# A change to a kernel

A Trainium2 kernel in Tile. Each change is traced through the code before it is run; then its result is given, and at the end why.

## The inputs

From the reference program:

~~~python
kernel_name = 'mk_decoder_postln_d2_seqx_r8_e5da28'
~~~

The reference program's inputs, by name, type and shape:

~~~text
x: float32 [4, 512, 128]
ctx_1024: float32 [4, 154, 128]
mask_BxS2_ik1: int32 [4, 154]
L0_attn_qkv_weight: float32 [384, 128]
L0_attn_qkv_weight_mask: float32 [384, 128]
L0_attn_out_weight: float32 [128, 128]
L0_attn_out_weight_mask: float32 [128, 128]
L0_attn_out_bias: float32 [128]
L0_attn_out_bias_mask: float32 [128]
L0_xattn_ln1_g: float32 [128]
L0_xattn_ln1_b: float32 [128]
L0_xattn_ln2_g: float32 [128]
L0_xattn_ln2_b: float32 [128]
L0_xattn_Wq: float32 [128, 1024]
L0_xattn_Wkv: float32 [128, 2048]
L0_xattn_Wo: float32 [1024, 128]
L0_ffn_router_w: float32 [16, 128]
L0_ffn_router_bias: float32 [16]
L0_ffn_up_proj: float32 [16, 128, 64]
L0_ffn_gate_proj: float32 [16, 128, 64]
L0_ffn_down_proj: float32 [16, 64, 128]
L0_ffn_sh_gate: float32 [128, 128]
L0_ffn_sh_up: float32 [128, 128]
L0_ffn_sh_down: float32 [128, 128]
L1_attn_Wq: float32 [128, 1024]
L1_attn_Wk: float32 [128, 1024]
L1_attn_Wv: float32 [128, 1024]
L1_attn_Wbeta: float32 [128, 16]
L1_attn_b_beta: float32 [16]
L1_attn_Wout: float32 [1024, 128]
L1_xattn_Wx: float32 [128, 128]
L1_xattn_bx: float32 [128]
L1_xattn_Wy: float32 [128, 128]
L1_xattn_by: float32 [128]
L1_xattn_Wv: float32 [128, 128]
L1_xattn_bv: float32 [128]
L1_ffn_Wr: float32 [8, 128]
L1_ffn_W1: float32 [8, 128, 512]
L1_ffn_b1: float32 [8, 512]
L1_ffn_Wo: float32 [512, 128]
L1_ffn_bo: float32 [128]
L1_ffn_gamma: float32 [128]
L1_ffn_beta: float32 [128]
~~~

## The kernel

This version passes the check below. Parts that the changes do not touch are left out, as marked.

~~~python
import itertools
import math
from contextlib import ExitStack
import concourse.bass as bass
import concourse.tile as tile
from concourse import mybir
from concourse._compat import with_exitstack
from concourse.masks import make_identity
F32 = mybir.dt.float32
F32R = mybir.dt.float32r
BF16 = mybir.dt.bfloat16
I32 = mybir.dt.int32
AF = mybir.ActivationFunctionType
ALU = mybir.AluOpType
AX = mybir.AxisListType
PSUM = bass.MemoryType.PSUM
P = 128
B = 4
T = 512
NT = T // P
S2 = 154
NC = B * S2
H = 16
KV = T + S2
KC = KV // 6
HC = S2 // 2
class _Skew:
    def __init__(self):
        self.now, self.due = 0, {}
    def later(self, steps, fn):
        self.due.setdefault(self.now + steps, []).append(fn)
    def step(self):
        self.now += 1
        for fn in self.due.pop(self.now, []):
            fn()
    def drain(self):
        while self.due:
            self.step()
@with_exitstack
def decoder_kernel(ctx: ExitStack, tc: tile.TileContext, a: dict, out: bass.AP):
    nc = tc.nc
    mm = nc.tensor.matmul
    const = ctx.enter_context(tc.tile_pool(name="const", bufs=1))
    res = ctx.enter_context(tc.tile_pool(name="res", bufs=1))
    small = ctx.enter_context(tc.tile_pool(name="small", bufs=4))
    def load(name, shape, src=None, pool=const, tag=None):
        t = pool.tile(shape, F32, tag=tag or name, name=name)
        nc.sync.dma_start(out=t, in_=a[name] if src is None else src)
        return t
    def load_row(name, n, pool=const):
        return load(name, [P, n], a[name].partition_broadcast(P), pool)
    def load_chunks(name, c, pool, tag=None):
        return load(name, [P, c, P], a[name].rearrange("(c p) d -> p c d", p=P), pool, tag)
    X = []
    for b in range(B):
        t = res.tile([P, NT, P], F32, tag=f"x{b}", name=f"x_in{b}")
        nc.sync.dma_start(
            out=t, in_=a["x"][b * T : (b + 1) * T, :].rearrange("(n p) d -> p n d", p=P)
        )
        X.append(t)
        if b == 0:
            s2_weights, s1_stack = ExitStack(), ExitStack()
            w2p = s2_weights.enter_context(tc.tile_pool(name="w2", bufs=1, side="right", reuse_waits="tile"))
# ... lines 64 to 71 stand in the diff
    nc.sync.dma_start(
        out=ctx_sb[:, 0:4, :], in_=a["ctx"][0 : 4 * P, :].rearrange("(n p) d -> p n d", p=P)
    )
    CR = NC - 4 * P
    nc.sync.dma_start(out=ctx_sb[0:CR, 4, :], in_=a["ctx"][4 * P : NC, :])
    ln1_g, ln1_b, ln2_g, ln2_b = (load(n, [P, 1]) for n in ("ln1_g", "ln1_b", "ln2_g", "ln2_b"))
    x_wq = load("x_wq", [P, 1024], pool=w2p)
    x_wk = load("x_wk", [P, 1024], a["x_wkv"][:, 0:1024], w2p)
    x_wv = load("x_wv", [P, 1024], a["x_wkv"][:, 1024:2048], w2p)
    x_wo = load_chunks("x_wo", 8, w2p)
    router_w = load("router_w", [P, 16], pool=w2p)
    router_b = load_row("router_b", 16, w2p)
    sh_gate = load("sh_gate", [P, P], pool=w2p)
    sh_up = load("sh_up", [P, P], pool=w2p)
    sh_down = load("sh_down", [P, P], pool=w2p)
    d_wb = load("d_wb", [P, H])
    d_bb = load_row("d_bb", H)
# ... lines 89 to 94 left out
    mhalf = const.tile([P, H], F32, tag="mhalf", name="mhalf")
    nc.gpsimd.memset(mhalf, -0.5)
    phalf = const.tile([P, H], F32, tag="phalf", name="phalf")
# ... lines 98 to 122 left out
    def norm_stats(src, n, eps, rows=P):
        st = small.tile([P, NT, 6], F32, tag="ln_st", name="ln_st")
        mv = small.tile([P, NT, 2], F32, tag="ln_mv", name="ln_mv")
# ... lines 126 to 129 left out
        ve = small.tile([P, NT], F32, tag="ln_ve", name="ln_ve")
        nc.gpsimd.tensor_scalar(ve[:rows, :n], mv[:rows, :n, 1], eps, None, ALU.add)
# ... lines 132 to 140 left out
    def layer_norm(dst, src, n, eps, rows=P):
        steps = norm_stats(src, n, eps, rows)
# ... lines 143 to 149 left out
        for _ in range(wait):
            yield
        apply(dst)
    def copy(dst, src):
        nc.sync.dma_start(out=dst.bitcast(I32), in_=src.bitcast(I32))
    def run(*gens):
        for g in gens:
            for _ in g:
                pass
    def transposed(psb, pool, x, k, bufs=None):
# ... lines 160 to 169 left out
    def split(pool, x, name, bufs=None, tag=None):
# ... lines 171 to 173 left out
        nc.vector.tensor_tensor(lo, x, hi, ALU.subtract)
# ... lines 175 to 177 left out
        mm(dst, ah, bh, start=True, stop=False)
        mm(dst, ah, bl, start=False, stop=False)
        mm(dst, al, bh, start=False, stop=True)
    s12 = ExitStack()
    w12 = s12.enter_context(tc.tile_pool(name="w12", bufs=1, side="right", reuse_waits="tile"))
    ctxT = const.tile([P, NC], F32, tag="ctxT", name="ctxT")
    ctxnT = w12.tile([P, NC], F32, tag="ctxnT", name="ctxnT")
    spare, ends, lns, kvs = [], [], {}, {}
    def bank(shape, name):
        return spare[0].tile(shape, F32, tag=spare[1], name=name)
    def step_ends():
        ends[:] = [x for x in ends if next(x, ends) is not ends]
    def context(dst):
        for k0, k1 in ((0, 4 * P), (4 * P, NC)):
# ... lines 192 to 201 left out
            else:
                nc.vector.tensor_scalar(dst[:, k0:k1], pc, ln1_g, ln1_b, ALU.mult, ALU.add)
# ... lines 204 to 207 left out
    def normed(b):
        ln = w12.tile([P, NT, P], F32, tag="ln", name=f"s2_ln{b}")
        lns[b] = ln
        yield from norm_steps(ln, X[b])
    def latents(b):
        ln = lns.pop(b)
        kv = w12.tile([P, KV], F32, tag="kv", name=f"s2_kv{b}")
# ... lines 215 to 219 left out
        nc.vector.tensor_scalar(
            kv[:, 0:T], pl.rearrange("p n t -> p (n t)"), ln2_g, ln2_b, ALU.mult, ALU.add
        )
        yield
        kvs[b] = split(w12, kv, f"s2kv{b}", tag="kv2")
        yield
    s23 = ExitStack()
# ... lines 227 to 236 stand in the diff
        def gated(dst, m, wt):
            nc.vector.scalar_tensor_tensor(dst, m, 0.0, wt, ALU.is_gt, ALU.mult)
        wg = s1_in.tile([P, 3 * P], F32, tag="wg", name="wg")
        sel = {}
        def select(g):
            for name, us in (("kh", (0, 2)), ("kl", (1,)), ("qh", (0, 1)), ("ql", (2,))):
                f = s1_in.tile([P, 4, 4, 8], F32, tag="self", name=f"self_{name}{g}", bufs=2)
# ... lines 244 to 246 left out
                        out=f[:, :, u, :], in_=f[:, :, u, :], pattern=[[-8, 4], [-1, 8]],
                        compare_op=ALU.not_equal, fill=1.0, base=-32 * g, channel_multiplier=1,
                    )
                t = s1_in.tile([P, P], F32R, tag=f"sel_{name}{g}", name=f"sel_{name}{g}")
                nc.scalar.copy(t, f.rearrange("p j u d -> p (j u d)"))
                sel[name, g] = t
        ones = s1_in.tile([P, 1], F32, tag="ones", name="ones")
# ... lines 254 to 266 stand in the diff
            for u in range(2):
                nc.gpsimd.affine_select(
                    out=r32[:, :, u], in_=r32[:, :, u], pattern=[[-32, 4]],
                    compare_op=ALU.not_equal, fill=1.0, base=-24 - u, channel_multiplier=1,
                )
# ... lines 272 to 289 stand in the diff
            px = bank([P, NT, P], f"s1_px{b}")
            for i in range(NT):
                nc.tensor.transpose(px[:, i, :], X[b][:, i, :], ident)
            yield
            xh = w.tile([P, T], F32R, tag="xh", name=f"s1_xh{b}")
            xl = w.tile([P, T], F32R, tag="xl", name=f"s1_xl{b}")
            nc.scalar.copy(xh, px.rearrange("p n t -> p (n t)"))
            yield
            nc.vector.tensor_tensor(xl, px.rearrange("p n t -> p (n t)"), xh, ALU.subtract)
            yield
            for i, n in enumerate("kq"):
# ... lines 301 to 309 left out
                nc.vector.scalar_tensor_tensor(l, pq, f, h, ALU.mult, ALU.subtract)
                qk[b, n] = h, l
                yield
            pv = bank([P, NT, P], f"s1_pv{b}")
            for i in range(NT):
                mm3(
                    pv[:, i, :], tuple(t[:, i * P : (i + 1) * P] for t in (xh, xl)),
# ... lines 317 to 327 stand in the diff
            for n, dst in (("k", Ks), ("q", Qs)):
                ps = bank([P, T], f"s1_s{n}{k}")
                mm(ps, sel[n + "h", g], qk[b, n][0], start=True, stop=False)
                mm(ps, sel[n + "l", g], qk[b, n][1], start=False, stop=True)
                yield
                t = w.tile([P, T], F32R, tag=f"{n}s", name=f"s1_{n}s{k}", bufs=3)
                if n == "k":
                    nc.scalar.activation(t, ps, AF.Identity, bias=ones)
                else:
                    nc.scalar.copy(t, ps)
                dst[k] = t
                yield
                yield
        def maxima():
# ... lines 342 to 353 stand in the diff
        def top(k, nm):
            mp = NM[k % 2]
            nc.vector.tensor_copy(mp[:, :, :, 24], nm)
# ... lines 357 to 363 stand in the diff
                    start=True, stop=True,
# ... lines 365 to 464 stand in the diff
                tt = slice(2 * i, 2 * i + 2)
                nc.vector.tensor_tensor(y[:, tt, :], pr, X[b][:, tt, :], ALU.add)
# ... lines 467 to 495 stand in the diff
            next(first)
        gated(wg, qkv_m, qkv_w)
        wg2 = split(s1_in, wg, "wg2")
        select(0)
        ones_rows()
        run(first, stack(0))
        gated(wo, out_m, out_w)
        gated(gb, out_bm, out_b)
        zeros(0)
        select(1)
        x_w2 = []
        for t, n in ((x_wq, "xq"), (x_wk, "xk"), (x_wv, "xv")):
            hi, lo = (
                w12.tile([P, 1024], F32R, tag=f"{n}_{i}", name=f"{n}_{i}") for i in "hl"
            )
            nc.scalar.copy(hi, t)
# ... lines 512 to 532 stand in the diff
            if k % 4 == 1 and k // 4 + 1 < B:
                steps.append(project(k // 4 + 1))
            elif k in (3, 10):
                steps.append(context(ctxT if k == 3 else ctxnT))
                steps.append(iter(range(6)))
            elif k == 11:
                steps.append(latents(0))
                steps.append(iter(range(9)))
            else:
                steps.append(iter(range(12)))
            if k == 6:
                ends.append(normed_context())
            if k == 8:
                ends.append(normed(0))
# ... lines 547 to 555 stand in the diff
            return tuple(
                w.tile([P, 2, n], F32R, tag=k, name=f"s2_{k}{p}") for k, n in (("KN", KV), ("QN", T))
            )
        kqn = [kq_tiles(0)]
        KA, QA = [], []
        for i in range(5):
# ... lines 562 to 565 left out
        VS, VL = [], []
        for i in range(2):
            t = w.tile([KC, 6, 2, 3, 64], F32R, tag=f"VS{i}", name=f"s2_VS{i}")
            nc.gpsimd.memset(t[:, :, :, 1, :].bitcast(F32), 1.0)
            VS.append(t)
# ... lines 571 to 575 left out
        spare[:] = psa, "a"
        def keys(p):
            b, m = p // 8, p % 8
            kv2 = kvs[b]
            cols = slice(m * P, (m + 1) * P)
            KN, QN = kqn.pop() if kqn else kq_tiles(p)
            for i in range(2):
                ks = slice(i * HK, min(KV, (i + 1) * HK))
# ... lines 584 to 588 left out
                nc.vector.tensor_tensor(KN[:, 1, ks], pk, KN[:, 0, ks], ALU.subtract)
                yield
            for u in range(2):
                r, ka = slice(64 * u, 64 * u + 64), KA[(2 * p + u) % 5]
# ... lines 593 to 604 left out
            nc.vector.scalar_tensor_tensor(
                QN[:, 1, :], pq, 0.125, QN[:, 0, :], ALU.mult, ALU.subtract
            )
            for u in range(2):
                r, qa = slice(64 * u, 64 * u + 64), QA[(2 * p + u) % 5]
# ... lines 610 to 618 left out
        def vals(p):
# ... lines 620 to 622 left out
            vc = slice(m * P, (m + 2) * P)
            for c2 in range(3):
                pv = bank([KC, 2, 4, 64], f"s2_pv{p}_{c2}")
                for i in range(2):
                    c = 2 * c2 + i
                    mm3(
                        pv[:, i].rearrange("p h d -> p (h d)"),
# ... lines 630 to 633 left out
                pvv = pv.rearrange("p i (r u) d -> p (i r) u d", u=2)
                cr = slice(4 * c2, 4 * c2 + 4)
                vh = VS[g].rearrange("p c r x d -> p (c r) x d")[:, cr, 0:3:2, :]
                nc.scalar.copy(vh, pvv)
                yield
                nc.vector.tensor_tensor(
                    VL[g].rearrange("p c r x d -> p (c r) x d")[:, cr, 0:3:2, :], pvv, vh, ALU.subtract
                )
                yield
        def maxima(p):
            m2 = small.tile([P, NT, 2, 2], F32, tag="m2", name=f"s2_m2{p}")
            for u in range(2):
                ka, qa = KA[(2 * p + u) % 5], QA[(2 * p + u) % 5]
                for qt in range(NT):
                    for i in range(2):
                        ks = slice(i * HK, min(KV, (i + 1) * HK))
                        at, tag = (psc, "c") if p == 0 and qt % 2 else (psm, "m")
                        sm = at.tile(
                            [P, ks.stop - ks.start], F32, tag=tag, name=f"s2_sm{p}_{u}{qt}{i}"
                        )
                        mm(
                            sm, qa[:, 0, qt * P : (qt + 1) * P], ka[:, 0, ks],
                            start=True, stop=True,
                        )
                        nc.vector.tensor_reduce(m2[:, qt, u, i : i + 1], sm, AX.X, ALU.max)
                        yield
            nm = small.tile([P, NT, 2], F32, tag="nm", name=f"s2_nm{p}")
            nc.vector.tensor_reduce(nm, m2, AX.X, ALU.max, negate=True)
            mb = small.tile([P, NT, 2, 2], BF16, tag="mb", name=f"s2_mb{p}")
            nc.vector.tensor_copy(mb[:, :, :, 0], nm)
            nc.vector.tensor_tensor(mb[:, :, :, 1], nm, mb[:, :, :, 0], ALU.subtract)
            yield
            yield
            pm = psm.tile([4, NT, P], F32, tag="m", name=f"s2_pm{p}")
            for qt in range(NT):
                mm(
                    pm[:, qt, :], mb[:, qt].rearrange("p u i -> p (u i)"), ident_b,
                    start=True, stop=True,
                )
            yield
            if p == 0:
# ... lines 675 to 681 stand in the diff
        late_e, late_h, late_l, acc = [], [], [], {}
        def weights(h, c2):
            n_ = f"{h}_{c2}"
            ka, qa = KA[h % 5], QA[h % 5]
            tag = ("x_wq", "x_wk", "x_wv")[(3 * h + c2) % 3]
            e = w2p.tile([KC, 2, T], F32, tag=tag, name=f"s2_e{n_}")
            for i in range(2):
                c = 2 * c2 + i
                ks = slice(c * KC, (c + 1) * KC)
                ps = psa.tile([KC, T], F32, tag="a", name=f"s2_st{n_}{i}")
                mm(ps, ka[:, 0, ks], qa[:, 0, :], start=True, stop=False)
                mm(ps, ka[0:66, 1, ks], qa[0:66, 1, :], start=False, stop=True)
                nc.scalar.activation(e[:, i, :], ps, AF.Exp)
                yield
            late_e.append((h, c2, e))
        def parts():
            h, c2, e = late_e.pop(0)
            el = w.tile([KC, 2, T], F32R, tag="el", name=f"s2_el{h}_{c2}", bufs=3)
            eh = w.tile([KC, 2, T], F32R, tag="eh", name=f"s2_eh{h}_{c2}", bufs=3)
            nc.scalar.copy(eh, e)
            nc.gpsimd.tensor_tensor(el, e, eh, ALU.subtract)
            late_h.append((h, c2, eh, 3 * h + c2))
            late_l.append((h, c2, el, 3 * h + c2))
        def operand(h):
            g, j = (h // 4) % 2, h % 4
            c0 = 64 * (j % 2)
            return tuple(
                t.rearrange("p c r x d -> p c r (x d)")[:, :, j // 2, c0 : c0 + P]
                for t in (VS[g], VL[g])
            )
        def values_h():
            h, c2, eh, _ = late_h.pop(0)
            if c2 == 0:
                acc[h] = psc.tile([P, T], F32, tag="c", name=f"s2_acc{h}")
            vs, vl = operand(h)
            for i in range(2):
                c = 2 * c2 + i
                mm(acc[h], vs[:, c], eh[:, i, :], start=(c == 0), stop=False)
                mm(acc[h], vl[:, c], eh[:, i, :], start=False, stop=False)
        def values_l():
            h, c2, el, _ = late_l.pop(0)
            vs, vl = operand(h)
            for i in range(2):
                c = 2 * c2 + i
                mm(acc[h], vs[:, c], el[:, i, :], start=False, stop=(c == 5))
            if c2 == 2:
                ends.append(finish(h))
        def finish(h):
            p = h // 2
            b, m = p // 8, p % 8
            lo, hi = slice(0, 64), slice(64, 128)
            if h % 2 == 0:
                outs[p] = w12.tile([P, T], F32, tag="oT", name=f"s2_oT{p}", bufs=4), w12.tile(
                    [P, T], F32, tag="rT", name=f"s2_rT{p}", bufs=2
                )
                r, s = lo, hi
            else:
                r, s = hi, lo
            a_ = acc.pop(h)
            o, rT = outs[p]
            nc.scalar.copy(rT[r], a_[s])
            yield
            nc.scalar.copy(o[r], a_[r])
            if h % 2 == 0:
                return
            for i in range(8):
                yield
                c = slice(i * 64, (i + 1) * 64)
                nc.vector.reciprocal(rT[:, c], rT[:, c])
            nc.gpsimd.tensor_tensor(o, o, rT, ALU.mult)
        def outcome(p):
            b, m = p // 8, p % 8
            if m == 1:
                ys[b] = w12.tile([P, NT, P], F32, tag="y", name=f"s2_y{b}")
            for i in range(2):
                pr = bank([P, 2, P], f"s2_pr{p}_{i}")
                for qt in range(2 * i, 2 * i + 2):
                    for j in range(2):
                        mm(
                            pr[:, qt % 2, :], outs[p - 1 + j][0][:, qt * P : (qt + 1) * P],
# ... lines 762 to 766 left out
                old = X[b][:, 2 * i : 2 * i + 2, :] if m == 1 else y
                nc.vector.tensor_tensor(y, pr, old, ALU.add)
                yield
            if m == 7:
                ends.append(norm_steps(X[b], ys[b]))
        def slot(s, tops, other, w_=None):
            next(other, None)
            if w_:
                next(w_)
            next(tops, None)
            if late_e:
                parts()
            if late_l and late_l[0][3] <= s - 3:
                values_l()
            next(tops, None)
            next(other, None)
            step_ends()
            if w_:
                next(w_)
                next(w_, None)
            next(tops, None)
            if late_h and late_h[0][3] <= s - 2:
                values_h()
# ... lines 790 to 806 stand in the diff
        NP_ = 8 * B
        with tc.manual_schedule():
            run(keys(0))
# ... lines 810 to 817 stand in the diff
                tops = maxima(p + 1) if p + 1 < NP_ else iter(())
                steps = [keys(p + 2) if p + 2 < NP_ else iter(range(9))]
                if p % 2 == 0:
                    steps.append(vals(p + 2) if p + 2 < NP_ else iter(range(9)))
                else:
                    b = p // 8 + 1
                    if p % 8 == 3 and b < B:
                        ends.append(normed(b))
                    if p % 8 == 5 and b < B:
                        steps.append(latents(b))
                    else:
                        steps.append(iter(range(3)))
                    steps.append(outcome(p - 2) if 2 < p < NP_ else iter(range(6)))
                other = itertools.chain(other, *steps)
                for k in range(6):
                    slot(6 * p + k, tops, other, weights(2 * p + k // 3, k % 3) if p < NP_ else None)
                run(tops)
    last = itertools.chain(other, outcome(NP_ - 1), iter(step_all, None))
    up_w = load("up_w", [P, 1024], pool=w2p, tag="x_wq")
    gate_w = load("gate_w", [P, 1024], pool=w2p, tag="x_wk")
    down_w = load_chunks("down_w", 8, w2p, tag="x_wv")
    s4_split, s4_right = ExitStack(), ExitStack()
    w4s = s4_split.enter_context(tc.tile_pool(name="w4s", bufs=1, reuse_waits="tile"))
    units = [(g, c) for g in range(2) for c in range(NT)]
    pre, delta, d4 = {}, {}, {}
    def own(kind, n, turns, shape, dtype=F32, k=""):
        i = n % turns
        early = i == 0 and kind != "qT" or i == 1 and kind in ("x", "kT")
        return d4["r" if early else "w"].tile(
            shape, dtype, tag=f"{kind}{k}{i}", name=f"s4_{kind}{n}_{k}", bufs=1
        )
    def rows(n, w, name, turns):
        dst = pre[n][name] = own(name, n, turns, [P, 8, 2, P])
        for m2 in range(4):
            pt = d4["bank"](f"s4_pt{n}", [P, 2, 2, P])
            for u in range(2):
                cols = slice((2 * m2 + u) * P, (2 * m2 + u + 1) * P)
# ... lines 855 to 857 left out
    def tokens4(n):
        g, c = units[n]
        px = d4["bank"](f"s4_px{n}", [P, 2, P])
        for i in range(2):
            nc.tensor.transpose(px[:, i, :], X[2 * g + i][:, c, :], ident)
# ... lines 863 to 866 left out
        nc.vector.tensor_tensor(lo, px, hi, ALU.subtract)
        pre[n] = {"x": (hi, lo)}
        yield 0
    def keys4(n):
# ... lines 871 to 873 left out
        u_["al"] = al = d4["d"].tile([2, H, 4, 32, 32], F32, tag="al", name=f"s4_ald{n}")
        u_["AD"] = AD = own("AD", n, 2, [P, 2, 2, 8, 64])
        pb = d4["bank"](f"s4_pb{n}", [P, 2, H])
# ... lines 877 to 901 left out
        sm = small.tile([P, 2, H], F32, tag="sm", name=f"s4_sm{n}", bufs=3)
# ... lines 903 to 947 left out
    def substitute(n, split):
        al = w2p.tile([P, 32, 32], F32, tag="x_wq", name=f"s4_al{n}")
        nc.sync.dma_start(out=al, in_=pre[n]["al"].rearrange("k h i s t -> (k h i) s t"))
        t = w2p.tile([P, 32, 32], F32, tag="x_wk", name=f"s4_t{n}")
# ... lines 952 to 955 left out
        for j in range(31):
            m = min(j + 1, split)
            for eng, e, c0, c1 in ((nc.gpsimd, "p", m, j + 1), (nc.vector, "v", 0, m)):
                if c0 == c1:
                    continue
                pr = d4["r"].tile([P, 256], F32, tag=f"pr{e}", name=f"s4_tp{n}_{j}{e}", bufs=1)
                pv = pr[:, 0 : (31 - j) * (c1 - c0)].rearrange("p (c i) -> p c i", c=c1 - c0)
# ... lines 963 to 972 left out
    with ExitStack() as st:
        w = st.enter_context(tc.tile_pool(name="s3_w", bufs=1, reuse_waits="tile"))
# ... lines 975 to 980 left out
        def bank3(shape, name):
            return psc.tile(shape, F32, tag="c", name=name)
# ... lines 983 to 1094 left out
        def outcome(b):
            hid = [hids.pop((b, c)) for c in range(9)]
            y = w.tile([P, NT, P], F32, tag="y", name=f"s3_y{b}")
            pr = psb.tile([P, NT, P], F32, tag="b", name=f"s3_pr{b}")
# ... lines 1099 to 1143 left out
        for _ in tokens(0):
# ... lines 1145 to 1156 left out
        for b in range(B):
            now[0] = b
            if b == 2:
# ... lines 1160 to 1162 left out
                d4["r"] = s4_right.enter_context(tc.tile_pool(name="s4_r", bufs=1, side="right", reuse_waits="tile"))
                d4["d"] = s4_right.enter_context(
                    tc.tile_pool(name="s4_d", bufs=2, space=bass.MemoryType.DRAM)
# ... lines 1166 to 1185 left out
        def at(tag, shape, name, dtype=F32, pool=None):
# ... lines 1187 to 1227 left out
        d5["some"] = some = small.tile([P, B], F32, tag="some", name="some", bufs=1)
# ... lines 1229 to 1241 left out
    def second_parts():
        def at(tag, shape, name, dtype=F32):
# ... lines 1244 to 1253 left out
        for i in range(2):
            pv = d4["bank"](f"s5_pv{i}", [HC, 4, P])
# ... lines 1256 to 1269 left out
    def attend(b):
        px = columns(b, "s5_px")
        yield
        xt, qT, sm, eT, y = (d5[n] for n in ("xt", "qT", "sm", "eT", "y"))
# ... lines 1274 to 1282 left out
        nm = small.tile([P, NT], F32, tag="nm5", name=f"s5_nm{b}")
# ... lines 1284 to 1317 left out
        nc.vector.tensor_scalar(tot, sums, d5["some"][:, b : b + 1], None, ALU.mult)
# ... lines 1319 to 1388 left out
    with ExitStack() as st:
        w = st.enter_context(tc.tile_pool(name="s4_w", bufs=2, reuse_waits="tile"))
        wk = st.enter_context(tc.tile_pool(name="s4", bufs=2, reuse_waits="tile"))
        psb = st.enter_context(tc.tile_pool(name="s4_b", bufs=8, space=PSUM, reuse_waits="tile"))
        def bank(name, shape=(P, 512)):
            return psb.tile(list(shape), F32, tag="b", name=name)
        d4["w"], d4["bank"] = w, lambda name, shape: bank(name, shape)
        for _ in tokens4(1):
# ... lines 1397 to 1410 left out
            t = w.tile([P, 8, P], F32, tag=f"WT{i}", name=f"s4_WT{i}", bufs=1) if i else w2p.tile([P, 8, P], F32, tag="x_wv", name=f"s4_WT{i}")
            nc.gpsimd.memset(t.rearrange("p h d -> p (h d)"), 0.0)
            WT.append(t)
        def place(n):
            td = pre[n]["td"]
            pre[n]["TT"] = TT = TTs[n % 2]
            for b in (0, 2, 1, 3):
                q, q1 = slice(32 * b, 32 * b + 32), slice(32 * (b % 2), 32 * (b % 2) + 32)
                nc.sync.dma_start(
                    out=TT[q, :, :, q1].rearrange("s k h t -> s (k h) t"),
                    in_=td[:, :, b].rearrange("k h s t -> s (k h) t"),
                )
        lo, hi = slice(0, 64), slice(64, 128)
        US = {}
        def solve(n, i):
# ... lines 1426 to 1443 left out
            def values(u):
                pv = bank(f"s4_pv{n}_{i}", [P, 4, 2, 64])
                mm3(
                    pv.rearrange("p m u d -> p (m u d)"), tuple(t[:, i, :] for t in x2),
                    tuple(t[:, 512 * u : 512 * u + 512] for t in delta["dv"]),
                )
                ms = slice(4 * u, 4 * u + 4)
                for p in range(2):
                    nc.vector.tensor_tensor(
                        z[p][:, ms, :], pv[:, :, p, :], bc_last(nk[:, p, ms], 64), ALU.mult
                    )
                return 648
# ... lines 1456 to 1503 left out
        def output(n, i):
# ... lines 1505 to 1508 left out
            oT = w2p.tile([P, 8, P], F32, tag="x_wo", name=f"s4_oT{n_}")
            for mh in range(2):
                ms = slice(4 * mh, 4 * mh + 4)
                ps = [bank(f"s4_ps{n_}_{mh}{p}", [P, 4, P]) for p in range(2)]
# ... lines 1513 to 1556 left out
            pr = bank(f"s4_pr{n_}", [P, P])
# ... lines 1558 to 1588 left out
        N = len(units)
# ... lines 1590 to 1614 left out
    with ExitStack() as st:
        w = st.enter_context(tc.tile_pool(name="s5_w", bufs=2, reuse_waits="tile"))
        psh = st.enter_context(tc.tile_pool(name="s5_h", bufs=1, space=PSUM, reuse_waits="tile"))
        psm = st.enter_context(tc.tile_pool(name="s5_m", bufs=2, space=PSUM, reuse_waits="tile"))
        psb = st.enter_context(tc.tile_pool(name="s5_b", bufs=2, space=PSUM, reuse_waits="tile"))
        rp = st.enter_context(tc.tile_pool(name="s5_raw", bufs=1, reuse_waits="tile"))
# ... lines 1621 to 1627 left out
        def bank(shape, name):
            return psb.tile(shape, F32, tag="b", name=name)
# ... lines 1630 to 1632 left out
        def experts(b, step):
# ... lines 1634 to 1636 left out
            def masked(e):
                pm = psm.tile([P, T], F32, tag="m", name=f"s6_pm{b}_{e}")
# ... lines 1639 to 1667 left out
        def outcome(b):
# ... lines 1669 to 1676 left out
            for i2 in range(2):
                ts = slice(2 * i2, 2 * i2 + 2)
                pr = bank([P, 2, P], f"s6_pr{b}_{i2}")
                for u in range(2):
                    i = 2 * i2 + u
                    for c in range(4):
                        mm(
                            pr[:, u, :], hid[c][:, i * P : (i + 1) * P], f_wo[:, c, :],
# ... lines 1685 to 1687 left out
                nc.vector.tensor_tensor(y[:, ts, :], pr, xb[:, ts, :], ALU.add)
                yield
            def stats(src, eps, k):
                st_ = small.tile([P, NT, 6], F32, tag="ln_st", name=f"s6_st{b}{k}")
                mv = small.tile([P, NT, 2], F32, tag="ln_mv", name=f"s6_mv{b}{k}")
# ... lines 1693 to 1696 left out
                ve = small.tile([P, NT], F32, tag="ln_ve", name=f"s6_ve{b}{k}")
                nc.gpsimd.tensor_scalar(ve, mv[:, :, 1], eps, None, ALU.add)
                rs = small.tile([P, NT], F32, tag="ln_rs", name=f"s6_rs{b}{k}")
# ... lines 1700 to 1703 left out
            for i in range(NT):
                nc.vector.scalar_tensor_tensor(
                    n1[:, i, :], y[:, i, :], mv[:, i, 0:1], f_g, ALU.subtract, ALU.mult
                )
            yield
            for i in range(NT):
                nc.vector.scalar_tensor_tensor(
                    y[:, i, :], n1[:, i, :], rs[:, i : i + 1], xg[:, i, :], ALU.mult, ALU.add
# ... lines 1712 to 1715 left out
            for i in range(NT):
                nc.vector.tensor_scalar(
                    x6[:, i, :], y[:, i, :], mv[:, i, 0:1], rs[:, i : i + 1],
                    ALU.subtract, ALU.mult,
# ... lines 1720 to 1730 left out
        def step():
            for g in list(gens):
                if next(g, gens) is gens:
                    gens.remove(g)
        for b in range(B):
            if b + 1 < B:
                gens.append(itertools.chain(attend(b + 1), route(b + 1, w)))
            experts(b, step)
            while gens:
                step()
            gens.append(outcome(b))
        run(*gens)
# ... lines 1743 to 1754 stand in the diff
        "x": i["x"].reshape(B * T, P),
        "ctx": i["ctx_1024"].reshape(NC, P),
# ... lines 1757 to 1764 stand in the diff
        "ln1_b": col(i["L0_xattn_ln1_b"]),
        "ln2_g": col(i["L0_xattn_ln2_g"]),
        "ln2_b": col(i["L0_xattn_ln2_b"]),
        "x_wq": i["L0_xattn_Wq"],
        "x_wkv": i["L0_xattn_Wkv"],
        "x_wo": i["L0_xattn_Wo"],
# ... lines 1771 to 1774 left out
        "down_w": i["L0_ffn_down_proj"].reshape(1024, P),
# ... lines 1776 to 1798 left out
def kernel(**inputs):
    import numpy as _np
    import concourse.bacc as _bacc
    from concourse.bass_utils import run_bass_kernel_spmd as _run
    nc = _bacc.Bacc("TRN2", target_bir_lowering=False, num_devices=1)
    arrays, aps = {}, {}
    for name, v in _layout({k: _np.asarray(v) for k, v in inputs.items()}).items():
        v = _np.ascontiguousarray(v)
        arrays[f"in_{name}_dram"] = v
        aps[name] = nc.dram_tensor(
            f"in_{name}_dram", v.shape, mybir.dt.from_np(v.dtype), kind="ExternalInput"
        ).ap()
    out = nc.dram_tensor("out_dram", (B * T, P), F32, kind="ExternalOutput").ap()
# ... lines 1812 to 1814 left out
    return r.results[0]["out_dram"].reshape(B, T, P)
~~~

## The check

Each version is built for the chip and then run in the instruction-level simulator with its race detector on. The run must end, and the outputs must be finite and agree with the reference within bounds. A version can fail by a data race, a semaphore race, a deadlock, NaN or inf, wrong values, a read of memory that it has not written, or a refusal by the build. The simulator fills memory that was never written with NaN and refuses most reads of bytes that still belong to an earlier tile. Tile gives a tile its slot at its first write; tiles of one tag take their slots in the order in which the code first writes them, while other ready work may be reordered; a deadlock over slots is found when the kernel is built. The race detector takes semaphore waits and drains, with what follows from them, as order. Queue order serves between TensorE's matmuls and transposes, except in the row-tile case below; on another engine it does not order a compute instruction's write after an earlier compute instruction's read, whatever the distance. It also counts as data races, when nothing orders them, two engines on one PSUM bank and 32-partition quadrant, reads included; two matmuls from different row tiles of one tiling mode into one bank and quadrant; and two Pool instructions in which different Q7 cores both read or both write the same 16 partitions, the cores being counted from each operand's start partition. A wait on an engine's compute instruction covers its earlier compute instructions. Most reads of SBUF or PSUM bytes last written under another tensor's name are refused, padding included.

## Change 1, to the kernel above

~~~diff
--- before.py
+++ after.py
@@ -64,8 +64,8 @@
             s1_in = s1_stack.enter_context(tc.tile_pool(name="s1_in", bufs=1, reuse_waits="tile"))
             qkv_w = load("qkv_w", [P, 3 * P], pool=s1_in)
             qkv_m = load("qkv_m", [P, 3 * P], pool=s1_in)
-    out_w = load("out_w", [P, 2, P], a["out_w"].rearrange("(c p) d -> p c d", p=P), s1_in)
-    out_m = load("out_m", [P, 2, P], a["out_m"].rearrange("(c p) d -> p c d", p=P), s1_in)
+    out_w = load("out_w", [P, 4, P], a["out_w"].rearrange("(c p) d -> p c d", p=P), s1_in)
+    out_m = load("out_m", [P, 4, P], a["out_m"].rearrange("(c p) d -> p c d", p=P), s1_in)
     out_b = load_row("out_b", P, pool=s1_in)
     out_bm = load_row("out_bm", P, pool=s1_in)
     ctx_sb = w2p.tile([P, 5, P], F32, tag="ctx", name="ctx_sb")
@@ -227,10 +227,10 @@
     s_dram = s12.enter_context(
         tc.tile_pool(name="s12_d", bufs=2, space=bass.MemoryType.DRAM)
     )
-    psa = s23.enter_context(tc.tile_pool(name="s1_a", bufs=3, space=PSUM, reuse_waits="tile"))
-    psm = s23.enter_context(tc.tile_pool(name="s1_m", bufs=2, space=PSUM, reuse_waits="tile"))
-    psb = s23.enter_context(tc.tile_pool(name="s1_b", bufs=1, space=PSUM, reuse_waits="tile"))
-    psc = s23.enter_context(tc.tile_pool(name="s1_c", bufs=2, space=PSUM, reuse_waits="tile"))
+    s1_psum = ExitStack()
+    psa = s1_psum.enter_context(tc.tile_pool(name="s1_a", bufs=3, space=PSUM, reuse_waits="tile"))
+    psm = s1_psum.enter_context(tc.tile_pool(name="s1_m", bufs=2, space=PSUM, reuse_waits="tile"))
+    psc = s1_psum.enter_context(tc.tile_pool(name="s1_c", bufs=1, space=PSUM, reuse_waits="tile"))
     with s1_stack as st:
         w = st.enter_context(tc.tile_pool(name="s1_w", bufs=1, reuse_waits="tile"))
         st.enter_context(tc.manual_schedule())
@@ -254,13 +254,11 @@
         NM = [
             s1_in.tile([P, NT, 4, 32], BF16, tag=f"NM{i}", name=f"s1_NM{i}") for i in range(2)
         ]
-        QM = [
-            [s1_in.tile([P, T], F32R, tag=f"QM{i}{j}", name=f"s1_QM{i}{j}") for j in range(4)]
-            for i in range(2)
+        VS = [
+            s1_in.tile([P, NT, H, 32], F32, tag=f"VS{i}", name=f"s1_VS{i}") for i in range(2)
         ]
-        VS = [
-            s1_in.tile([P, NT, 4, P], F32R, tag=f"VS{i}", name=f"s1_VS{i}") for i in range(2)
-        ]
+        for t in VS:
+            nc.gpsimd.memset(t.rearrange("p n h c -> p (n h c)"), 1.0)
         def ones_rows():
             r32 = s1_in.tile([P, 4, 2], F32, tag="r32", name="r32")
             nc.gpsimd.memset(r32.rearrange("p j u -> p (j u)"), 0.0)
@@ -272,18 +270,12 @@
             nc.vector.tensor_reduce(ones, r32.rearrange("p j u -> p (j u)"), AX.X, ALU.add)
         def zeros(i):
             nc.gpsimd.memset(NM[i].rearrange("p n j c -> p (n j c)"), 0.0)
-            for t in QM[i]:
-                nc.gpsimd.memset(t.bitcast(F32), 0.0)
-            t = VS[i]
-            nc.gpsimd.memset(t.rearrange("p n j c -> p (n j c)").bitcast(F32), 0.0)
-            for j in range(4):
-                nc.gpsimd.memset(t[:, :, j, 64 + 16 * j : 80 + 16 * j].bitcast(F32), 1.0)
-        wo = w12.tile([P, 2, P], F32, tag="wo", name="wo")
+        wo = w12.tile([P, 4, P], F32, tag="wo", name="wo")
         gb = s1_in.tile([P, P], F32, tag="gb", name="gb")
         scale = 1.0 / math.sqrt(P)
         units = [(b, g) for b in range(B) for g in range(4)]
         N = len(units)
-        qk, V, Qs, Ks, oT = ({} for _ in range(5))
+        qk, Qs, Ks, oT = ({} for _ in range(4))
         whole = set()
         spare[:] = psa, "a"
         def project(b):
@@ -317,11 +309,7 @@
                     tuple(t[:, 2 * P :] for t in wg2),
                 )
             yield
-            pvh = pv.rearrange("p n (h d) -> p n h d", d=8)
-            V[b] = w.tile([P, NT, H, 2, 8], F32R, tag="v", name=f"s1_v{b}", bufs=2)
-            nc.scalar.copy(V[b][:, :, :, 0, :], pvh)
-            yield
-            nc.vector.tensor_tensor(V[b][:, :, :, 1, :], pvh, V[b][:, :, :, 0, :], ALU.subtract)
+            nc.scalar.copy(VS[b % 2][:, :, :, 0:8], pv.rearrange("p n (h d) -> p n h d", d=8))
             yield
         def stack(k):
             b, g = units[k]
@@ -342,12 +330,17 @@
             for k in range(N):
                 nm = small.tile([P, NT, 4], F32, tag="nm", name=f"s1_nm{k}")
                 for qt in range(NT):
-                    for j in range(4):
-                        r = slice(32 * j, 32 * j + 32)
-                        sm = psm.tile([P, T], F32, tag="m", name=f"s1_sm{k}_{qt}_{j}")
-                        mm(sm, Qs[k][r, qt * P : (qt + 1) * P], Ks[k][r, :], start=True, stop=True)
+                    for jp in range(2):
+                        sm = psm.tile([P, 2, T], F32, tag="m", name=f"s1_sm{k}_{qt}_{jp}")
+                        for u in range(2):
+                            j = 2 * jp + u
+                            r = slice(32 * j, 32 * j + 32)
+                            mm(
+                                sm[:, u, :], Qs[k][r, qt * P : (qt + 1) * P], Ks[k][r, :],
+                                start=True, stop=True,
+                            )
                         nc.vector.tensor_reduce(
-                            nm[:, qt, j : j + 1], sm, AX.X, ALU.max, negate=True
+                            nm[:, qt, 2 * jp : 2 * jp + 2], sm, AX.X, ALU.max, negate=True
                         )
                         yield
                 ends.append(top(k, nm))
@@ -357,7 +350,7 @@
             nc.vector.tensor_tensor(mp[:, :, :, 25], nm, mp[:, :, :, 24], ALU.subtract)
             for _ in range(4):
                 yield
-            pm = psm.tile([P, NT, P], F32, tag="m", name=f"s1_pm{k}")
+            pm = bank([P, NT, P], f"s1_pm{k}")
             for qt in range(NT):
                 mm(
                     pm[:, qt, :], mp[:, qt].rearrange("p j c -> p (j c)"), ident_b,
@@ -365,100 +358,70 @@
                 )
             q = Qs[k]
             nc.vector.tensor_tensor(q, pm.rearrange("p n t -> p (n t)"), q.bitcast(F32), ALU.add)
-            for j in range(4):
-                r = slice(32 * j, 32 * j + 32)
-                copy(QM[k % 2][j][r, :], q[r, :])
-        def place(k, j):
-            b, g = units[k]
-            nc.vector.tensor_copy(
-                VS[k % 2][:, :, j, 16 * j : 16 * j + 16].rearrange("p n (u d) -> p n u d", u=2),
-                V[b][:, :, 4 * g + j],
-            )
-        late_e, late_h, late_l, acc = [], [], [], {}
+        es, acc = {}, {}
         def weights(s):
             k, kt, jp = s // 8, s % 8 // 2, s % 2
-            e = w2p.tile([P, 2, T], F32, tag=("x_wq", "x_wk", "x_wv")[s % 3], name=f"s1_e{s}")
+            e = w.tile([P, 2, T], F32, tag="e", name=f"s1_e{s}", bufs=6)
+            ps = [psa.tile([P, T], F32, tag="a", name=f"s1_st{s}_{u}") for u in range(2)]
             for u in range(2):
-                ps = psa.tile([P, T], F32, tag="a", name=f"s1_st{s}_{u}")
+                r = slice(64 * jp + 32 * u, 64 * jp + 32 * u + 32)
+                mm(ps[u], Ks[k][r, kt * P : (kt + 1) * P], Qs[k][r, :], start=True, stop=True)
+            for u in range(2):
+                nc.scalar.activation(e[:, u, :], ps[u], AF.Exp)
+            es[s] = e
+        def values(s):
+            k, kt = s // 8, s % 8 // 2
+            b, g = units[k]
+            if kt == 0:
+                acc[k] = psc.tile([P, T], F32, tag="c", name=f"s1_acc{k}")
+            e = [es.pop(s), es.pop(s + 1)]
+            for j in range(4):
                 mm(
-                    ps, Ks[k][:, kt * P : (kt + 1) * P], QM[k % 2][2 * jp + u],
-                    start=True, stop=True,
-                )
-                nc.scalar.activation(e[:, u, :], ps, AF.Exp)
-                yield
-            late_e.append((s, e))
-        def parts():
-            s, e = late_e.pop(0)
-            el = w.tile([P, 2, T], F32R, tag="el", name=f"s1_el{s}", bufs=4)
-            eh = w.tile([P, 2, T], F32R, tag="eh", name=f"s1_eh{s}", bufs=3)
-            free = s >= 8 * N - 16
-            if s % 8 in (7,) or free and s % 2:
-                nc.vector.tensor_copy(eh, e)
+                    acc[k][32 * j : 32 * j + 32, :], VS[b % 2][:, kt, 4 * g + j, :],
+                    e[j // 2][:, j % 2, :], start=(kt == 0), stop=(kt == 3),
+                )
+            if kt == 3:
+                finish(k)
+        def finish(k):
+            b, g = units[k]
+            if g == 0 and b % 2 == 0:
+                o = w.tile([P, T], F32, tag="oT", name=f"s1_oT{b}_{g}")
             else:
-                nc.scalar.copy(eh, e)
-            if s % 8 in (2, 6) and not free or free and s % 2 == 0:
-                ends.append(low_part(el, e, eh))
-            else:
-                nc.gpsimd.tensor_tensor(el, e, eh, ALU.subtract)
-            late_h.append((s, eh))
-            late_l.append((s, el))
-        def low_part(el, e, eh):
-            yield
-            nc.vector.tensor_tensor(el, e, eh, ALU.subtract)
-        def values(s, e, low):
-            k, kt, jp = s // 8, s % 8 // 2, s % 2
-            if s % 8 == 0 and not low:
-                acc[k] = psc.tile([P, T], F32, tag="c", name=f"s1_acc{k}")
-            for u in range(2):
-                j = 2 * jp + u
-                mm(
-                    acc[k], VS[k % 2][:, kt, j, :], e[:, u, :],
-                    start=(s % 8 == 0 and u == 0 and not low), stop=(s % 8 == 7 and u == 1 and low),
-                )
-            if s % 8 == 7 and low:
-                ends.append(finish(k))
-        def finish(k, acc=acc):
+                o = w12.tile([P, T], F32, tag="oT", name=f"s1_oT{b}_{g}", bufs=4)
+            nc.scalar.copy(o, acc.pop(k))
+            oT[b, g] = o
+            ends.append(scaled(k, o))
+        def scaled(k, o):
             b, g = units[k]
-            t, gg = g // 2, slice(64 * (g % 2), 64 * (g % 2) + 64)
-            if g % 2 == 0:
-                oT[b, t] = w12.tile([P, T], F32, tag="oT", name=f"s1_oT{b}_{t}", bufs=4), w12.tile(
-                    [P, T], F32, tag="rT", name=f"s1_rT{b}_{t}", bufs=2
-                )
-            a_ = acc.pop(k)
-            o, rT = oT[b, t]
-            nc.scalar.copy(rT[gg], a_[64:128])
-            yield
-            nc.scalar.copy(o[gg], a_[0:64])
             if g == 2:
                 nc.gpsimd.tensor_tensor(X[b], X[b], bc_mid(gb, NT), ALU.add)
-            if g % 2 == 0:
-                return
-            sd = s_dram.tile([8, T], F32, tag="sd", name=f"s1_sd{b}_{t}")
-            nc.sync.dma_start(out=sd, in_=rT[0:P:16, :])
-            rc = small.tile([P, 32], F32, tag="rc", name=f"s1_rc{b}_{t}", bufs=1)
-            nc.sync.dma_start(out=rc, in_=sd.rearrange("h (c e) -> (h c) e", c=16))
+            sd = s_dram.tile([4, T], F32, tag="sd", name=f"s1_sd{k}")
+            nc.sync.dma_start(out=sd, in_=o[8:P:32, :])
+            rc = small.tile([P, 16], F32, tag="rc", name=f"s1_rc{k}", bufs=2)
+            nc.sync.dma_start(out=rc, in_=sd.rearrange("h (c e) -> (h c) e", c=32))
             for _ in range(9):
                 yield
             nc.vector.reciprocal(rc, rc)
-            rd = s_dram.tile([8, T], F32, tag="rd", name=f"s1_rd{b}_{t}")
-            nc.sync.dma_start(out=rd.rearrange("h (c e) -> (h c) e", c=16), in_=rc)
-            for h in range(8):
+            rd = s_dram.tile([4, T], F32, tag="rd", name=f"s1_rd{k}")
+            nc.sync.dma_start(out=rd.rearrange("h (c e) -> (h c) e", c=32), in_=rc)
+            rT = w12.tile([P, T], F32, tag="rT", name=f"s1_rT{k}", bufs=2)
+            for j in range(4):
                 nc.sync.dma_start(
-                    out=rT[16 * h : 16 * h + 16, :], in_=rd[h].partition_broadcast(16)
+                    out=rT[32 * j : 32 * j + 32, :], in_=rd[j].partition_broadcast(32)
                 )
             for _ in range(8):
                 yield
             nc.gpsimd.tensor_tensor(o, o, rT, ALU.mult)
-            whole.add((b, t))
+            whole.add((b, g))
         def outcome(b):
             y = w12.tile([P, NT, P], F32, tag="y", name=f"s1_y{b}")
             for i in range(2):
                 pr = bank([P, 2, P], f"s1_pr{b}_{i}")
                 for qt in range(2 * i, 2 * i + 2):
-                    for t in range(2):
+                    for g in range(4):
                         mm(
-                            pr[:, qt % 2, :], oT[b, t][0][:, qt * P : (qt + 1) * P], wo[:, t, :],
-                            start=(t == 0), stop=(t == 1),
+                            pr[:, qt % 2, :], oT[b, g][:, qt * P : (qt + 1) * P], wo[:, g, :],
+                            start=(g == 0), stop=(g == 3),
                         )
                 yield
                 yield
@@ -467,29 +430,16 @@
                 yield
             ends.append(norm_steps(X[b], y))
         def slot(s, tops, other):
-            w_ = weights(s) if s < 8 * N else None
             next(other, None)
-            if w_:
-                next(w_)
-            if late_e:
-                parts()
-            if late_l and late_l[0][0] <= s - 4:
-                values(*late_l.pop(0), True)
+            if s < 8 * N:
+                weights(s)
+            next(other, None)
             next(tops, None)
+            step_ends()
+            if s % 2 and s >= 3:
+                values(s - 3)
             next(other, None)
-            if s < 8 * N + 3:
-                step_ends()
-            if w_:
-                next(w_)
-                next(w_, None)
-            if late_h and late_h[0][0] <= s - 2:
-                values(*late_h.pop(0), False)
-            next(tops, None)
-            if s < 8 * N + 3:
-                step_ends()
-            if s % 8 >= 4 and s // 8 + 1 < N:
-                place(s // 8 + 1, s % 4)
-            next(other, None)
+            step_ends()
         tops = maxima()
         first = project(0)
         for _ in range(3):
@@ -512,21 +462,16 @@
             nc.gpsimd.tensor_tensor(lo, t, hi, ALU.subtract)
             x_w2.append((hi, lo))
         wq2, wk2, wv2 = x_w2
-        for i in range(16):
+        for i in range(8):
             next(tops)
-            if i == 9:
+            if i == 4:
                 run(stack(1))
         zeros(1)
         select(2)
-        for i in range(10):
+        for i in range(5):
             next(tops)
             step_ends()
-            if i < 8 and i % 2 == 0:
-                place(0, i // 2)
-        for i in range((10 + 1) // 2, 4):
-            place(0, i)
         select(3)
-        spare[:] = psb, "b"
         other = iter(range(2))
         for k in range(N + 1):
             steps = [stack(k + 2) if k + 2 < N else iter(range(6))]
@@ -547,9 +492,15 @@
             steps.append(outcome(k // 4 - 1) if k % 4 == 1 and k > 4 else iter(range(6)))
             other = itertools.chain(other, *steps)
             for i in range(8):
-                if 8 * k + i < 8 * N + 5:
+                if 8 * k + i < 8 * N + 3:
                     slot(8 * k + i, tops, other)
+        run(other)
     last = outcome(B - 1)
+    s1_psum.close()
+    psa = s23.enter_context(tc.tile_pool(name="s2_a", bufs=3, space=PSUM, reuse_waits="tile"))
+    psm = s23.enter_context(tc.tile_pool(name="s2_m", bufs=2, space=PSUM, reuse_waits="tile"))
+    psb = s23.enter_context(tc.tile_pool(name="s2_b", bufs=1, space=PSUM, reuse_waits="tile"))
+    psc = s23.enter_context(tc.tile_pool(name="s2_c", bufs=2, space=PSUM, reuse_waits="tile"))
     with ExitStack() as st:
         w = st.enter_context(tc.tile_pool(name="s2_w", bufs=1, reuse_waits="tile"))
         def kq_tiles(p):
@@ -675,7 +626,7 @@
                 nc.vector.tensor_copy(
                     QA[0][64:66, 1, :], pm[0:2].rearrange("p n t -> p (n t)")
                 )
-            mr = w.tile([4, T], F32R, tag="mr", name=f"s2_mr{p}", bufs=2)
+            mr = w.tile([4, T], F32R, tag="mr", name=f"s2_mr{p}")
             nc.vector.tensor_copy(mr, pm.rearrange("p n t -> p (n t)"))
             for u in range(p == 0, 2):
                 copy(QA[(2 * p + u) % 5][64:66, 1, :], mr[2 * u : 2 * u + 2, :])
@@ -790,17 +741,6 @@
             next(tops, None)
             step_ends()
             next(other, None)
-        def left_over(steps):
-            while (B - 1, 1) not in whole:
-                yield
-            yield
-            for _ in range(2):
-                spare[:] = psa, "a"
-                for _ in range(3):
-                    next(steps)
-                spare[:] = psb, "b"
-                yield
-            run(steps)
         def step_all():
             step_ends()
             return ends or None
@@ -810,8 +750,11 @@
             more = itertools.chain(keys(1), vals(0))
             for _ in maxima(0):
                 next(more, None)
+                step_ends()
             run(more)
-            ends.append(left_over(last))
+            while (B - 1, 3) not in whole:
+                step_ends()
+            run(last)
             spare[:] = psb, "b"
             other = iter(range(2))
             for p in range(NP_ + 2):
@@ -1743,12 +1686,14 @@
     s4_right.close()
     s2_weights.close()
 def _layout(i):
+    import numpy as _np
     def experts(w):
         return w.transpose(1, 0, 2).reshape(w.shape[1], -1)
     def row(v):
         return v.reshape(-1)
-    def twice(w):
-        return w.reshape(H, 8, P)[:, [0, 1, 2, 3, 4, 5, 6, 7] * 2].reshape(2 * P, P)
+    def apart(w):
+        w = w.reshape(H, 8, P)
+        return _np.concatenate([w, _np.zeros((H, 24, P), w.dtype)], 1).reshape(4 * P, P)
     def col(v):
         return v.reshape(-1, 1)
     return {
@@ -1757,8 +1702,8 @@
         "mask": row(i["mask_BxS2_ik1"]),
         "qkv_w": i["L0_attn_qkv_weight"].T,
         "qkv_m": i["L0_attn_qkv_weight_mask"].T,
-        "out_w": twice(i["L0_attn_out_weight"].T),
-        "out_m": twice(i["L0_attn_out_weight_mask"].T),
+        "out_w": apart(i["L0_attn_out_weight"].T),
+        "out_m": apart(i["L0_attn_out_weight_mask"].T),
         "out_b": row(i["L0_attn_out_bias"]),
         "out_bm": row(i["L0_attn_out_bias_mask"]),
         "ln1_g": col(i["L0_xattn_ln1_g"]),
~~~

### Trace

1. Hunks in order.
 - `out_w`/`out_m` become `[P, 4, P]`.
 - The stage 1 PSUM pools move to `s1_psum`: `psa` 3, `psm` 2, `psc` 1, and no `psb`.
 - `QM` goes. `VS` becomes fp32 `[P, NT, H, 32]`, set to 1.0 once. `wo` grows.
 - `project` writes V straight into `VS[b % 2]`.
 - `maxima` fills a two-bank tile per head pair; `top` takes `pm` from `bank`.
 - `weights`/`values` use 32-row tiles and 32-column tiles. The hi/lo parts of `e` go.
 - `finish`/`scaled` handle one group each, and `outcome` sums four.
 - `slot`, the prelude and the tail are rescheduled. Stage 2 opens fresh PSUM pools, `mr` loses a buffer, and `left_over` becomes a plain run.
 - `_layout` pads the output weights.

2. Layout. `apart` gives H blocks of 32 rows, 8 real and 24 zero: 512 rows, so `"(c p) d"` gives c = 4 and matches `[P, 4, P]`. Chunk g holds heads 4g to 4g+3 at rows 32j. `acc` rows 32j..32j+7 hold V sums; rows 32j+8..32j+31 hold sums of `e`, because `VS` columns 8..31 stay 1.0. `o[8:P:32, :]` picks rows 8, 40, 72 and 104: four denominators. `sd` as `(h c) e` with c = 32 is 128 by 16, which is `rc`. After the multiply the padding rows are about 1 and meet zero weights, since `gated` multiplies by `wt` = 0. The values are right.

3. PSUM space. `sm` is `[P, 2, T]` fp32, 4096 bytes, so two banks. 3 + 2*2 + 1 = 8 banks. Stage 2 has 3 + 2 + 1 + 2 = 8, opened after `s1_psum.close()`. Each matmul writes `sm[:, u, :]`, exactly one bank. The reduce reads two banks at once; the Trainium skill's advanced details say one instruction may read several banks. This fits.

4. Do different row tiles meet in one bank? In `maxima`, u = 0 and u = 1 go to separate banks; a slot's next use waits for its `tensor_reduce`. In `weights`, `ps[0]` and `ps[1]` are separate tiles. Reuse of a `psa` slot passes through the ACT or DVE read of the old tile, so a semaphore chain orders the two row tiles. `pm` reads all 128 rows and takes a `psa` slot under the same chain. No pair is left to queue order across row tiles.

5. Does `start` in `values` erase another head? The output is `acc[k][32 * j : 32 * j + 32, :]`, one quadrant per j. The skill's PSUM page says `first_mm` clears the bank only on the quadrants written, and that groups in different quadrants are independent. Operands are fp32, not float32r, so the note about a forced `col_grp` does not concern them. Contraction is over 128 partitions, so there is one row tile. Each quadrant gets kt = 0..3, start on the first, stop on the last. Starts at 0, 32, 64 and 96 are legal column positions.

6. `es` indices. At s = 3, `values(0)` pops 0 and 1, both written. At s = 129, `values(126)` pops 126 and 127, k = 15, kt = 3, then `finish(15)`. Slots run to 130. `e[j // 2][:, j % 2, :]` matches j = 2*jp+u. At most four `e` tiles await reading, against 6 buffers.

7. Is Q biased before `weights` reads it? The prelude makes 8 + 5 steps of `tops`. Step 9 appends `top(0)`; five `step_ends` follow, and the fifth call does `pm` and the add. For later k, `top(k)` is appended at slot 8k-5 and its fifth call comes at 8k-3, before 8k. Unit k of `maxima` starts at slot 8k-13; `stack(k)` starts in loop k-2 and sets both tiles by its fifth step, at latest slot 8k-14 with a lag of 2. Unit 1 starts at the ninth step, after `run(stack(1))`.

8. Can `psa` run out of slots with work still unissued? `weights` takes two and issues both reads itself. `bank` tiles live across yields: `px` and `pr` for three steps of `other`. Three steps cross at most one `weights`, so 1 + 2 = 3. `pm` lands at slot 5 of each eight, where the steps are 16 to 18. The printed parts of `project`, together with a 12-step slot, suggest 11 steps now. At k = 1 `pq` of q is then read at step 17, before that slot's `pm`; at k = 9 `pv` is likewise copied at 17. `outcome` begins at step 18 or later, at or after that point. Even in strict rotation no tile waits on a later instruction. The middle of `project` is left out; with slots taken from the free pool the conclusion does not need it.

9. `w12` tag `oT`, 4 slots. Batch 0 puts g = 0 in `w` and three in `w12`; unit 4 takes the fourth at slot 41. Unit 5 needs one at slot 49. `outcome(0)` issues its last matmuls at about slot 47. Batch 1 uses four; unit 8 goes to `w`, and unit 9 comes at 81 against `outcome(1)` by 79. Unit 13 comes at 113 against `outcome(2)` by 111. No cycle over slots.

10. Is `o` scaled before `outcome` reads it? `scaled(3)` starts at slot 33 and needs 18 calls, two per slot, ending at 42. `outcome(0)` starts near 45. `rT` lives from s+5 to s+9 after its unit, well within its two buffers. `scaled(15)` has three calls by slot 130; the rest run in stage 2, where `while (B - 1, 3) not in whole` forces the end before `run(last)`. It has already unpacked `units`, and uses only `w12`, `small` and `s_dram`, all needed on into stage 2.

11. `VS` overwrite. `project(2)` writes `VS[0]` during k = 5; unit 3's last `values` is at slot 33. The `memset` of ones is issued before `project(0)` copies, and the later copies touch only columns 0:8. Stage 2 rebinds `VS`, but no stage 1 user remains after `run(other)`. `spare` still names the old `psa` until `spare[:] = psa, "a"` before `keys`; no printed `bank` call falls between.

12. SBUF. Stage 1 drops `QM` 16 KiB, `el`/`eh` 28 and `v` 8, and gains `e` 24, `oT` 2, weights 2 and `wo` 1. Stage 2 gains 1 KiB from `wo` and loses 2 from `mr`. `mr` with one buffer waits on its two copies, issued right after it, so no cycle. Both totals fall.

13. Weighing. No race, slot cycle or wrong index was found. The riskiest new access is the four-quadrant accumulation in `acc`, closed by the per-quadrant output slice and its flags. The remaining risk is a build rule for fp32 column tiles, or an unprinted yield count. Forecast: the version passes.

Verdict before the run: it passes the check (chance of passing: 80 in 100).

### Result

The version passed the check. It also gave the right result on a Trainium2 chip.

## Why change 1 passed

A near version deadlocked:

~~~text
DeadlockException: Deadlock detected!
Tile s2_oT0_3308 (needed by I-3320, InstTensorCopy from kernel.py::695) is waiting for a slot of tag 'oT' of pool 'w12' (bufs=4); all of that tag's slots are held by s1_oT3_0_2553, s1_oT3_1_2711, s1_oT3_2_2821, s1_oT3_3_2896.
Tile s2_pk3_0_3364 (needed by I-3365, InstMatmult from kernel.py::178) is waiting for a slot of tag 'b' of pool 's2_b' (bufs=1); all of that tag's slots are held by s2_pv2_2_3321.
If the tiles on a line above must be live at the same time, raise bufs= for their tag or give some of them another tag.
  line 1765, in kernel: with tile.TileContext(nc, schedule_with_timeline_sim=True) as tc:
~~~

From that version to this one:

~~~diff
--- before.py
+++ after.py
@@ -742,15 +742,4 @@
             step_ends()
             next(other, None)
-        def left_over(steps):
-            while (B - 1, 3) not in whole:
-                yield
-            yield
-            for _ in range(2):
-                spare[:] = psa, "a"
-                for _ in range(3):
-                    next(steps)
-                spare[:] = psb, "b"
-                yield
-            run(steps)
         def step_all():
             step_ends()
@@ -762,6 +751,9 @@
             for _ in maxima(0):
                 next(more, None)
+                step_ends()
             run(more)
-            ends.append(left_over(last))
+            while (B - 1, 3) not in whole:
+                step_ends()
+            run(last)
             spare[:] = psb, "b"
             other = iter(range(2))
~~~

The tightest place is tag `oT` of pool `w12`, `bufs=4`. With one tile per head group, batch 3 fills all four slots with `s1_oT3_0` to `s1_oT3_3`, and they stay held until the matmuls of `outcome(B - 1)`. Stage 2's `finish(0)` needs a fifth tile from the same tag. The lines that keep this right are `while (B - 1, 3) not in whole: step_ends()` and `run(last)`, both issued before the slot loop that reaches `finish(0)`.

The near version queued `ends.append(left_over(last))`. `scaled(15)` needs 18 calls and had three by the end of stage 1. The two printed `step_ends()` calls per slot add twelve through slot 5, making 15. `values_l` appends `finish(0)` in slot 5, and its second call there writes `s2_oT0`. So the readers that free the slots come later in the manual schedule than the write that waits for one. The message's first line names exactly this. Its second line, `s2_pk3_0` waiting behind `s2_pv2_2`, is likely a consequence: the copy that reads `pv` is on the same engine, behind the blocked copy.

Before the change, `left_over` was safe because each batch held two `oT` tiles, which left two of the four slots free.

The trace in hindsight. The forecast was right. Step 10 decided it: it noted that `while (B - 1, 3) not in whole` finishes `scaled(15)` before `run(last)`. Its counts hold: 18 calls, three of them by slot 130. The `maxima(0)` loop now supplies at least 16 further calls against the 15 needed.

Step 9 counted `oT` only within stage 1 and never set `s1_oT3_0` to `s1_oT3_3` against `s2_oT0`, the one real slot hazard, so its "No cycle over slots" was not fully earned. Step 8's "suggest 11 steps" rested on left-out lines. The pass settles those slot doubts for the build, and the chip's right result supports step 5's per-quadrant accumulation.

To carry over. When a change increases the live tiles of a tag that a later stage shares, count the slots across the stage boundary, and check that in a manual schedule the reads that free them are issued before the later stage's first write to that tag that would find no slot free.
